# Start-up waits on constants and weights, and the drain schedule of the last attention unit, in the windowed-attention stage

A Trainium2 kernel in raw Bass, reviewed for correctness before it was run.

## The reference

~~~python
import numpy as np
import jax
import jax.numpy as jnp
def _softmax(x, axis=-1):
    return jax.nn.softmax(x, axis=axis)
def _gelu(x):
    return jax.nn.gelu(x, approximate=True)
def _silu(x):
    return jax.nn.silu(x)
def _sigmoid(x):
    return jax.nn.sigmoid(x)
def _layernorm(x, axis=-1, eps=1e-05):
    m = jnp.mean(x, axis=axis, keepdims=True)
    v = jnp.var(x, axis=axis, keepdims=True)
    return (x - m) / jnp.sqrt(v + eps)
def _scatter_add(tgt, idx, src, axis=0):
    return tgt.at[idx].add(src)
def _segment_sum(src, seg, n):
    return jax.ops.segment_sum(src, seg, n)
kernel_name = 'mk_seq_postln_d1_jaxref_r4_fe2dde'
def setup_inputs(seed: int=0):
    np.random.seed(seed)
    _w = jnp.asarray
    def _L0_attn_setup():
        import jax, jax.numpy as jnp
        import numpy as np
        import math
        NUM_HEADS = 16
        ATTN_WIDTH = 64
        key = jax.random.key(seed)
        ks = jax.random.split(key, 5)
        B, S, C, H = (2, 512, 256, 256)
        scale = 0.02
        return {'x': jax.random.normal(ks[0], (B, S, C), dtype=jnp.float32), 'Wq': jax.random.normal(ks[1], (C, H), dtype=jnp.float32) * scale, 'Wk': jax.random.normal(ks[2], (C, H), dtype=jnp.float32) * scale, 'Wv': jax.random.normal(ks[3], (C, H), dtype=jnp.float32) * scale, 'Wo': jax.random.normal(ks[4], (H, C), dtype=jnp.float32) * scale}
    _L0_attn_in = _L0_attn_setup()
    def _L0_ffn_setup():
        import jax, jax.numpy as jnp
        import numpy as np
        LATENT = 256
        LEAF_W = 64
        DEPTH = 4
        N_LEAVES = 2 ** DEPTH
        N_NODES = 2 ** DEPTH - 1
        B, S = (4, 512)
        def _fff_params(key, prefix):
            ks = jax.random.split(key, 4)
            d, h, l, n = (LATENT, LEAF_W, N_LEAVES, N_NODES)
            s_in = 1.0 / np.sqrt(d).astype(np.float32)
            s_h = 1.0 / np.sqrt(h).astype(np.float32)
            return {f'{prefix}_node_w': jax.random.normal(ks[0], (n, d), jnp.float32) * s_in, f'{prefix}_node_b': jax.random.normal(ks[1], (n,), jnp.float32) * s_in, f'{prefix}_w1': jax.random.normal(ks[2], (l, d, h), jnp.float32) * s_in, f'{prefix}_b1': jnp.zeros((l, h), jnp.float32), f'{prefix}_w2': jax.random.normal(ks[3], (l, h, d), jnp.float32) * s_h, f'{prefix}_b2': jnp.zeros((l, d), jnp.float32)}
        def _fff(x, node_w, node_b, w1, b1, w2, b2):
            Bx, Sx, D = x.shape
            xf = x.reshape(-1, D)
            N = xf.shape[0]
            cur = jnp.zeros((N,), jnp.int32)
            for _ in range(DEPTH):
                pw = node_w[cur]
                score = jnp.einsum('nd,nd->n', xf, pw) + node_b[cur]
                cur = 2 * cur + 1 + (score >= 0).astype(jnp.int32)
            leaf = cur - N_NODES
            sel = jax.nn.one_hot(leaf, N_LEAVES, dtype=xf.dtype)
            hidden_all = jax.nn.relu(jnp.einsum('nd,ldh->lnh', xf, w1) + b1[:, None, :])
            hidden = hidden_all * sel.T[:, :, None]
            out = jnp.einsum('lnh,lho->no', hidden, w2) + sel @ b2
            return out.reshape(Bx, Sx, D)
        key = jax.random.key(seed)
        kx, kq, kk, kv = jax.random.split(key, 4)
        inp = {'x': jax.random.normal(kx, (B, S, LATENT), jnp.float32)}
        inp.update(_fff_params(kq, 'q'))
        inp.update(_fff_params(kk, 'k'))
        inp.update(_fff_params(kv, 'v'))
        return inp
    _L0_ffn_in = _L0_ffn_setup()
    _d = {'L0_attn_x': _L0_attn_in['x'], 'L0_attn_Wq': _L0_attn_in['Wq'], 'L0_attn_Wk': _L0_attn_in['Wk'], 'L0_attn_Wv': _L0_attn_in['Wv'], 'L0_attn_Wo': _L0_attn_in['Wo'], 'L0_ffn_q_node_w': _L0_ffn_in['q_node_w'], 'L0_ffn_q_node_b': _L0_ffn_in['q_node_b'], 'L0_ffn_q_w1': _L0_ffn_in['q_w1'], 'L0_ffn_q_b1': _L0_ffn_in['q_b1'], 'L0_ffn_q_w2': _L0_ffn_in['q_w2'], 'L0_ffn_q_b2': _L0_ffn_in['q_b2'], 'L0_ffn_k_node_w': _L0_ffn_in['k_node_w'], 'L0_ffn_k_node_b': _L0_ffn_in['k_node_b'], 'L0_ffn_k_w1': _L0_ffn_in['k_w1'], 'L0_ffn_k_b1': _L0_ffn_in['k_b1'], 'L0_ffn_k_w2': _L0_ffn_in['k_w2'], 'L0_ffn_k_b2': _L0_ffn_in['k_b2'], 'L0_ffn_v_node_w': _L0_ffn_in['v_node_w'], 'L0_ffn_v_node_b': _L0_ffn_in['v_node_b'], 'L0_ffn_v_w1': _L0_ffn_in['v_w1'], 'L0_ffn_v_b1': _L0_ffn_in['v_b1'], 'L0_ffn_v_w2': _L0_ffn_in['v_w2'], 'L0_ffn_v_b2': _L0_ffn_in['v_b2']}
    _x0 = _d['L0_attn_x']
    _d['L0_attn_x'] = jax.random.normal(jax.random.fold_in(jax.random.key(seed), 1), (8, 1024, 256), dtype=_x0.dtype)
    del _x0
    return _d
def reference(L0_attn_x, L0_attn_Wq, L0_attn_Wk, L0_attn_Wv, L0_attn_Wo, L0_ffn_q_node_w, L0_ffn_q_node_b, L0_ffn_q_w1, L0_ffn_q_b1, L0_ffn_q_w2, L0_ffn_q_b2, L0_ffn_k_node_w, L0_ffn_k_node_b, L0_ffn_k_w1, L0_ffn_k_b1, L0_ffn_k_w2, L0_ffn_k_b2, L0_ffn_v_node_w, L0_ffn_v_node_b, L0_ffn_v_w1, L0_ffn_v_b1, L0_ffn_v_w2, L0_ffn_v_b2):
    def _L0_attn_ref(x, Wq, Wk, Wv, Wo):
        import jax, jax.numpy as jnp
        import numpy as np
        import math
        NUM_HEADS = 16
        ATTN_WIDTH = 64
        B, S, C = x.shape
        H = NUM_HEADS
        dh = Wq.shape[1] // H
        def split_heads(t):
            return t.reshape(B, S, H, dh).transpose(0, 2, 1, 3)
        q = split_heads(x @ Wq)
        k = split_heads(x @ Wk)
        v = split_heads(x @ Wv)
        scores = jnp.einsum('bhqd,bhkd->bhqk', q, k) / math.sqrt(dh)
        scores = jnp.exp(scores - jnp.max(scores, axis=-1, keepdims=True))
        i = jnp.arange(S)[:, None]
        j = jnp.arange(S)[None, :]
        d = j - i
        half = ATTN_WIDTH // 2
        mask = (d <= half - 1) & (d >= -half)
        scores = jnp.where(mask, scores, 0.0)
        weights = jax.nn.softmax(scores, axis=-1)
        out = jnp.einsum('bhqk,bhkd->bhqd', weights, v)
        out = out.transpose(0, 2, 1, 3).reshape(B, S, H * dh)
        return out @ Wo
    def _L0_ffn_ref(x, q_node_w, q_node_b, q_w1, q_b1, q_w2, q_b2, k_node_w, k_node_b, k_w1, k_b1, k_w2, k_b2, v_node_w, v_node_b, v_w1, v_b1, v_w2, v_b2):
        import jax, jax.numpy as jnp
        import numpy as np
        LATENT = 256
        LEAF_W = 64
        DEPTH = 4
        N_LEAVES = 2 ** DEPTH
        N_NODES = 2 ** DEPTH - 1
        B, S = (4, 512)
        def _fff_params(key, prefix):
            ks = jax.random.split(key, 4)
            d, h, l, n = (LATENT, LEAF_W, N_LEAVES, N_NODES)
            s_in = 1.0 / np.sqrt(d).astype(np.float32)
            s_h = 1.0 / np.sqrt(h).astype(np.float32)
            return {f'{prefix}_node_w': jax.random.normal(ks[0], (n, d), jnp.float32) * s_in, f'{prefix}_node_b': jax.random.normal(ks[1], (n,), jnp.float32) * s_in, f'{prefix}_w1': jax.random.normal(ks[2], (l, d, h), jnp.float32) * s_in, f'{prefix}_b1': jnp.zeros((l, h), jnp.float32), f'{prefix}_w2': jax.random.normal(ks[3], (l, h, d), jnp.float32) * s_h, f'{prefix}_b2': jnp.zeros((l, d), jnp.float32)}
        def _fff(x, node_w, node_b, w1, b1, w2, b2):
            Bx, Sx, D = x.shape
            xf = x.reshape(-1, D)
            N = xf.shape[0]
            cur = jnp.zeros((N,), jnp.int32)
            for _ in range(DEPTH):
                pw = node_w[cur]
                score = jnp.einsum('nd,nd->n', xf, pw) + node_b[cur]
                cur = 2 * cur + 1 + (score >= 0).astype(jnp.int32)
            leaf = cur - N_NODES
            sel = jax.nn.one_hot(leaf, N_LEAVES, dtype=xf.dtype)
            hidden_all = jax.nn.relu(jnp.einsum('nd,ldh->lnh', xf, w1) + b1[:, None, :])
            hidden = hidden_all * sel.T[:, :, None]
            out = jnp.einsum('lnh,lho->no', hidden, w2) + sel @ b2
            return out.reshape(Bx, Sx, D)
        q = _fff(x, q_node_w, q_node_b, q_w1, q_b1, q_w2, q_b2)
        k = _fff(x, k_node_w, k_node_b, k_w1, k_b1, k_w2, k_b2)
        v = _fff(x, v_node_w, v_node_b, v_w1, v_b1, v_w2, v_b2)
        scale = 1.0 / np.sqrt(LATENT).astype(np.float32)
        attn = jax.nn.softmax(jnp.einsum('bqd,bkd->bqk', q, k) * scale, axis=-1)
        return jnp.einsum('bqk,bkd->bqd', attn, v)
    x = L0_attn_x
    x = _layernorm(x + _L0_attn_ref(x, L0_attn_Wq, L0_attn_Wk, L0_attn_Wv, L0_attn_Wo), axis=-1)
    x = _layernorm(x + _L0_ffn_ref(x, L0_ffn_q_node_w, L0_ffn_q_node_b, L0_ffn_q_w1, L0_ffn_q_b1, L0_ffn_q_w2, L0_ffn_q_b2, L0_ffn_k_node_w, L0_ffn_k_node_b, L0_ffn_k_w1, L0_ffn_k_b1, L0_ffn_k_w2, L0_ffn_k_b2, L0_ffn_v_node_w, L0_ffn_v_node_b, L0_ffn_v_w1, L0_ffn_v_b1, L0_ffn_v_w2, L0_ffn_v_b2), axis=-1)
    return x
_drawn_inputs = setup_inputs
def setup_inputs(seed=0):
    import zlib
    import numpy as np
    out = dict(_drawn_inputs(seed))
    spreads = {'L0_ffn_q_b1': (0.0, 0.8),
     'L0_ffn_q_b2': (0.0, 0.8),
     'L0_ffn_k_b1': (0.0, 0.8),
     'L0_ffn_k_b2': (0.0, 0.8),
     'L0_ffn_v_b1': (0.0, 0.628),
     'L0_ffn_v_b2': (0.0, 0.324)}
    factors = {'L0_attn_Wq': 8.0,
     'L0_attn_Wk': 8.0,
     'L0_attn_Wv': 8.0,
     'L0_attn_Wo': 8.0,
     'L0_ffn_q_node_w': 4.778,
     'L0_ffn_q_node_b': 8.0,
     'L0_ffn_q_w1': 5.577,
     'L0_ffn_q_w2': 4.635,
     'L0_ffn_k_node_w': 4.694,
     'L0_ffn_k_node_b': 8.0,
     'L0_ffn_k_w1': 5.46,
     'L0_ffn_k_w2': 4.635,
     'L0_ffn_v_node_b': 4.153}
    for name, (base, spread) in spreads.items():
        noise = np.random.default_rng([zlib.crc32(name.encode()), seed]).standard_normal(out[name].shape)
        drawn = base * np.exp(spread * noise) if base else spread * noise
        out[name] = jnp.asarray(drawn.astype(out[name].dtype))
    for name, factor in factors.items():
        out[name] = (out[name] * factor).astype(out[name].dtype)
    return out
~~~

## The kernel before

This version passed the check below.

Parts that the change does not touch are left out, as marked.

~~~python
from contextlib import ExitStack
import concourse.bass as bass
from concourse import mybir
from concourse.alu_op_type import AluOpType as ALU
ACT = mybir.ActivationFunctionType
F32 = mybir.dt.float32
F32R = mybir.dt.float32r
BF16 = mybir.dt.bfloat16
P = 128
LN_EPS = 1e-5
B, S, C = 8, 1024, 256
HEADS, DH = 16, 16
WIN = 64
HALO = WIN // 2
QT = S // P
NBLK = S // WIN
GH = 8
DV = DH + 1
XPAD = HALO + S + (P - HALO)
VT = XPAD // P
KPAD = HALO + S + HALO
STEPS = GH * QT
SPLIT_ROWS = 6 * DH
ROWS = SPLIT_ROWS + 3
JOBS = {
# ... lines 26 to 28 left out
PROJ = "qkd"
WIN_LAG, TOTAL_LAG, PAIR_LAG = 9, 18, 19
EXP_LAGS = 10, 11, 12, 13
WEIGHT_LAGS = 13, 14
PV_LAGS = 15, 16
STACK_INC = 16 * 6
# ... lines 35 to 54 left out
def before(kinds, b, g, j):
    if isinstance(b, int):
        return counted(kinds, b, g, j)
    return counted(kinds, 2, g, j) + (b - 2) * (counted(kinds, 3, 0, 0) - counted(kinds, 2, 0, 0))
ALL_JOBS = "mTqkXVSO"
SPLIT_JOBS = "mTqkX"
def wait(eng, sem, value):
    if isinstance(value, int) and value <= 0:
        return
    eng.wait_ge(sem, value)
def alone(eng):
    eng.nop(nofuse=True)
def wait_alone(eng, sem, value):
    if not isinstance(value, int) or value > 0:
        eng.wait_ge(sem, value)
        alone(eng)
def window_attention(nc, x, w_q, w_k, w_v, w_o, x1):
    with ExitStack() as ctx:
        def sb(name, shape, dt=F32):
            return ctx.enter_context(nc.sbuf_tensor(name, shape, dt))
        def psum(name, shape):
            return ctx.enter_context(nc.psum_tensor(name, shape, F32))
        def sem(name):
            return ctx.enter_context(nc.semaphore(name))
# ... lines 79 to 95 left out
        above = sb("above", [P, 4, S // 2])
        row_max = [sb(f"row_max{g}", [P, STEPS]) for g in (0, 1)]
        m_parts = sb("m_parts", [STEPS, 3, P], BF16)
        m_rest = sb("m_rest", [STEPS, P])
        v_tiles = sb("v_tiles", [P, VT, HEADS, DV])
        v_win = [sb(f"v_win{g}", [P, NBLK, GH, DV]) for g in (0, 1)]
# ... lines 102 to 119 left out
        s_w = sem("weights_loaded")
        s_const = sem("constants_step")
        s_whi = sem("weights_hi")
        s_wlo = sem("weights_lo")
        s_x = sem("x_loaded")
        s_xres = sem("x_res_loaded")
# ... lines 126 to 150 left out
        s_att = sem("attention_pair")
        s_vsum1 = sem("v_sum_copied")
        s_vwin = [sem(f"v_win_loaded{g}") for g in (0, 1)]
        s_stats = sem("stats_ready")
        s_mv = sem("mean_var_ready")
        s_veps = sem("var_eps_ready")
        s_rstd = sem("rstd_ready")
        s_norm = sem("x1_ready")
        s_store = sem("x1_stored")
        block = ctx.enter_context(nc.Block())
        def x_tiles(t, b):
            return t[bass.ds(b, 1), :, :].rearrange("o (t p) c -> p (o t) c", p=P)
        def batches(eng, unit):
            unit(-1, 0)
            unit(-1, 1)
            unit(0, 0)
            unit(0, 1)
            unit(1, 0)
            unit(1, 1)
            with eng.Fori(2, B - 1) as b:
                unit(b, 0)
                unit(b, 1)
            unit(B - 1, 0)
            unit(B - 1, 1)
            unit(B, 0)
            unit(B, 1)
        def has(b, lo, hi):
            return (lo <= b < hi) if isinstance(b, int) else lo <= 2 and hi > 6
        def has_scores(b):
            return not isinstance(b, int) or 0 <= b < B
        def job_at(step, lag):
            s = step - 1 - lag
            return s // 4 if s >= 0 and s % 4 == 0 else None
        def jobs(b, g, step, lag):
            j = job_at(step, lag)
            if j is not None and j < len(JOBS[g]):
                name = JOBS[g][j]
                bb = b if isinstance(b, int) else 2
                if present(name[0], bb, g):
                    yield j, name[0], int(name[1:] or 0)
        def late(b, g, step, lag):
            u = 2 * b + g
            for age in (2, 1):
                if isinstance(b, int) and not 0 <= u - age < 2 * B:
                    continue
                for h in range(GH):
                    if QT * h + lag == step + STEPS * (age - 1):
                        yield u - age, (g - age) % 2, h
        @block.sync
        def _(sp):
            for i, w in enumerate((w_q, w_k, w_v, w_o)):
                sp.dma_start(w_raw[:, i], w.rearrange("(a p) n -> p a n", p=P)).then_inc(s_w, 16)
            wait_alone(sp, s_const, 17)
            def unit(b, g):
                u = 2 * b + g
                if not isinstance(b, int) or 1 <= u <= 2 * B:
                    wait_alone(sp, s_mparts, u)
                    for part in range(3):
                        row = SPLIT_ROWS + part
                        sp.dma_start(q_stack[1 - g][row:row + 1, :, :],
                                     m_parts[:, part, :]).then_inc(s_mrow, 16)
                if g == 0 and has(b, -1, 0):
                    sp.dma_start(x_in[:], x_tiles(x, 0)).then_inc(s_x, 16)
                if g == 0 and has(b, 2, B + 1):
                    store(b - 2)
                    wait_alone(sp, s_store, 16 * (b - 1))
                if g == 0 and has(b, 0, B - 1):
                    wait_alone(sp, s_jmm, before(ALL_JOBS, b, 0, 0))
                    sp.dma_start(x_in[:], x_tiles(x, b + 1)).then_inc(s_x, 16)
                if g == 1 and has(b, 0, B):
                    values(b, 1)
                if g == 1 and isinstance(b, int) and b == B:
                    residual(b)
                for h in range(GH):
                    if g == 1 and h == 0 and has(b, 1, B):
                        residual(b)
                    if g == 0 and h == 6 and has(b, 0, B):
                        values(b, 0)
                    if not isinstance(b, int) or 0 <= u + 1 < 2 * B:
                        load_stack(b, g, h)
            def residual(b):
                wait_alone(sp, s_jmm, before(ALL_JOBS, b, 1, JOBS[1].index("X3") + 1))
                sp.dma_start(y[:], x_tiles(x, b - 1)).then_inc(s_xres, 16)
            def values(b, g):
                wait_alone(sp, s_jdone, before(ALL_JOBS, b, 0, JOBS[0].index("V4")) + 1)
                wait_alone(sp, s_pv, GH * (2 * b + g - 1))
                hs = slice(GH * g, GH * g + GH)
                sp.dma_start(v_win[g][:, 0::2], v_tiles[:, 0:VT - 1, hs]).then_inc(s_vwin[g], 16)
                sp.dma_start(v_win[g][0:64, 1::2], v_tiles[64:P, 0:VT - 1, hs]).then_inc(s_vwin[g], 16)
                sp.dma_start(v_win[g][64:P, 1::2], v_tiles[0:64, 1:VT, hs]).then_inc(s_vwin[g], 16)
            def load_stack(b, g, h):
                u = 2 * b + g
                n = 1 - g
                if h == 0:
                    wait_alone(sp, s_parts, 5 * (u + 2))
                    wait_alone(sp, s_twice, 5 * (u + 2))
                wait_alone(sp, s_win, GH * (u - 1) + h + 1)
                wait_alone(sp, s_diff, STEPS * u + QT * (h + 1))
                rows = slice(DH * h, DH * h + DH)
                half = SPLIT_ROWS // 2
                for parts, stack, cols in ((q_parts, q_stack[n], slice(0, S)),
                                           (k_parts, k_stack[n], slice(HALO, HALO + S)),
                                           (d_parts, d_stack, slice(0, S // 2))):
                    if parts is q_parts:
                        sources = parts[rows, 1:4, :], parts[rows, 0:3, :]
                    else:
                        sources = parts[rows, 0:1, :].to_broadcast([DH, 3, parts.shape[2]]), parts[rows, 1:4, :]
                    for i, src in enumerate(sources):
# ... lines 259 to 266 left out
        def _(pool):
            n = 0
            def const(ins):
                nonlocal n
                n += 1
                ins.then_inc(s_const, 1)
            const(nc.gpsimd.memset(ident[:], 0.0))
            const(nc.gpsimd.memset(window[:], 1.0))
            pool.wait_ge(s_const, 2)
            const(nc.gpsimd.affine_select(out=ident[:], in_=ident[:], compare_op=ALU.not_equal, fill=1.0,
                                          base=0, pattern=[[-1, P]], channel_multiplier=1))
            const(nc.gpsimd.affine_select(out=window[:], in_=window[:], compare_op=ALU.is_ge, fill=0.0,
                                          base=0, pattern=[[-1, WIN]], channel_multiplier=1))
            pool.wait_ge(s_const, 4)
            const(nc.gpsimd.affine_select(out=window[:], in_=window[:], compare_op=ALU.is_ge, fill=0.0,
                                          base=WIN - 1, pattern=[[1, WIN]], channel_multiplier=-1))
            const(nc.gpsimd.memset(ones[:], 1.0))
            const(nc.gpsimd.memset(neg_half[:], -0.5))
            for g in (0, 1):
                const(nc.gpsimd.memset(k_stack[g][0:ROWS, :, 0:HALO], 0.0))
                const(nc.gpsimd.memset(k_stack[g][0:ROWS, :, HALO + S:KPAD], 0.0))
            pool.wait_ge(s_const, 11)
            for g in (0, 1):
                const(nc.gpsimd.memset(k_stack[g][SPLIT_ROWS:ROWS, :, HALO:HALO + S], 1.0))
            pool.wait_ge(s_const, 13)
            const(nc.gpsimd.memset(v_tiles[:, :, :, DH:DV], 1.0))
            pool.wait_ge(s_const, 14)
            const(nc.gpsimd.memset(v_tiles[0:HALO, 0, :, DH:DV], 0.0))
            pool.wait_ge(s_const, 15)
            const(nc.gpsimd.memset(v_tiles[HALO:64, VT - 1, :, DH:DV], 0.0))
            assert n == 16
            pool.wait_ge(s_const, 16)
            nc.gpsimd.memset(v_tiles[64:P, VT - 1, :, DH:DV], 0.0).then_inc(s_const, 1)
            def unit(b, g):
                u = 2 * b + g
                if g == 0 and has(b, 2, B + 1):
                    spread(b - 2)
                for s in range(STEPS):
                    for j, kind, i in jobs(b, g, s, 3):
                        if kind == "m":
                            pool.wait_ge(s_jdone, before(ALL_JOBS, b, g, j) + 1)
                            wait(pool, s_mrow, 48 * (u - 1))
                            alone(pool)
                            nc.gpsimd.tensor_copy(m_parts[:, 1, :], m_rest[:]).then_inc(s_mmid, 1)
                            pool.wait_ge(s_mmid, u)
                            nc.gpsimd.tensor_tensor(m_parts[:, 2, :], m_rest[:], m_parts[:, 1, :],
                                                    ALU.subtract).then_inc(s_mparts, 1)
                        if kind in PROJ:
                            k = before(PROJ, b, g, j)
                            parts = {"q": q_parts, "k": k_parts, "d": d_parts}[kind]
                            low = 3 if kind == "q" else 1
                            cols = slice(512 * i, 512 * i + 512)
                            pool.wait_ge(s_mid, k + 1)
                            nc.gpsimd.tensor_tensor(parts[:, low, cols], rest[:], parts[:, 2, cols],
                                                    ALU.subtract).then_inc(s_parts, 1)
                    for w, o, h in late(b, g, s, PAIR_LAG):
                        if h % 2:
                            pair(b, g, w, h // 2)
                    if s == QT * (GH - 1) + PAIR_LAG - STEPS and g == 1 and has(b, 0, B):
                        pool.wait_ge(s_jdone, before(ALL_JOBS, b, 1, 0))
                        wait(pool, s_tot, 2 * GH * b)
                        alone(pool)
                        nc.gpsimd.tensor_copy(v_sum[1][:], v_sum[0][:, GH:HEADS, :]).then_inc(s_vsum1, 1)
            def pair(b, g, w, p):
                k = 4 * w + p
                pool.wait_ge(s_inv, k + 1)
                if p == 0:
                    wait(pool, s_jdone, before(ALL_JOBS, b, g, JOBS[g].index("T1") + 1))
                t = total[:, p % 2].rearrange("p (a q) d -> p a q d", a=2)
                r = inv[:, p % 2].rearrange("p (a q) -> p a q", a=2).unsqueeze(3).to_broadcast([P, 2, QT, DH])
                dst = att[:, :, 32 * p:32 * p + 32].rearrange("p q (a d) -> p a q d", a=2)
                for a in (0, 1):
                    ins = nc.gpsimd.tensor_tensor(dst[:, a], t[:, a, :, 0:DH], r[:, a], ALU.mult)
                ins.then_inc(s_att, 1)
            def spread(b):
                pool.wait_ge(s_mv, QT * (b + 1))
                alone(pool)
                nc.gpsimd.tensor_scalar(var_eps[:], mean_var[:, :, 1], LN_EPS, None, ALU.add).then_inc(s_veps, 1)
                pool.wait_ge(s_veps, b + 1)
                nc.gpsimd.tensor_tensor(rstd[:], var_eps[:], neg_half[:], ALU.pow).then_inc(s_rstd, 1)
            batches(pool, unit)
            spread(B - 1)
        @block.tensor
        def _(pe):
            pe.wait_ge(s_const, 17)
            pe.wait_ge(s_wlo, 4)
            pe.wait_ge(s_whi, 4)
            def three(out, l_hi, l_lo, r_hi, r_lo, first, last):
                for n, (l, r) in enumerate(((l_hi, r_hi), (l_lo, r_hi), (l_hi, r_lo))):
                    ins = nc.tensor.matmul(out, l, r, start=first and n == 0, stop=last and n == 2)
                return ins
            def job(b, g, j, kind, i, part):
                u = 2 * b + g
                if part == 0:
                    wait(pe, s_jdone, before(ALL_JOBS, b, g, j))
                    if JOBS[g][j - 1] == "d0":
                        wait(pe, s_kdiff, before("d", b, g, j))
                    if kind == "m":
                        pe.wait_ge(s_max, STEPS * u)
                        alone(pe)
                    if kind == "T":
                        pe.wait_ge(s_att, 4 * (u - 1))
                    if kind == "X":
                        pe.wait_ge(s_x, 16 * (b + 2))
                if kind == "m" and part == 1:
                    ins = nc.tensor.transpose(p_job[0:64, 0:P], row_max[1 - g][:], ident[:])
                if kind == "T":
                    for q in (2 * part, 2 * part + 1):
                        ins = nc.tensor.transpose(p_job[:, P * q:P * q + P], att[:, 4 * i + q, :], ident[:])
                if kind == "X":
                    c, half = i // 2, i % 2
                    for q in (2 * part, 2 * part + 1):
                        ins = nc.tensor.transpose(p_job[:, P * q:P * q + P],
                                                  x_in[:, 4 * half + q, P * c:P * c + P], ident[:])
                if kind in "qk":
                    w, c = PROJ.index(kind), part
                    m = slice(P * (1 - g), P * (1 - g) + P)
                    cols = slice(HALO + 512 * i, HALO + 512 * i + 512)
                    ins = three(p_job[:], w_hi[:, w, c, m], w_lo[:, w, c, m],
                                xt_hi[:, c, cols], xt_lo[:, c, cols], c == 0, c == 1)
                if kind == "V" and (i < VT // 2 or part == 1):
                    t = 2 * i + (part if i < VT // 2 else 0)
                    for c in (0, 1):
                        cols = slice(P * t, P * t + P)
                        ins = three(p_job[:, C * (t % 2):C * (t % 2) + C], xt_hi[:, c, cols],
                                    xt_lo[:, c, cols], w_hi[:, 2, c, :], w_lo[:, 2, c, :], c == 0, c == 1)
                if kind == "S" and part == 1:
                    for t in range(VT):
                        ins = nc.tensor.matmul(p_job[:, 0:C].rearrange("p (h d) -> p h d", d=DH),
                                               ones[:].to_broadcast([P, P]),
                                               v_tiles[:, t, :, 0:DH], start=t == 0, stop=t == VT - 1)
                if kind == "O":
                    q = 2 * i + part
                    for c in (0, 1):
                        cols = slice(P * q, P * q + P)
                        ins = three(p_job[:, C * (q % 2):C * (q % 2) + C], at_hi[:, c, cols],
                                    at_lo[:, c, cols], w_hi[:, 3, c, :], w_lo[:, 3, c, :], c == 0, c == 1)
                if part == 1:
                    ins.then_inc(s_jmm, 1)
            def unit(b, g):
                cur = has_scores(b)
                u = 2 * b + g
                for s in range(STEPS):
                    if cur:
                        if s == 0:
                            scores(u, g, 0, s_diff)
                        if s + 1 < STEPS:
                            scores(u, g, s + 1, s_diff)
                        scores(u, g, s, s_half)
                    for part in (0, 1):
                        for j, kind, i in jobs(b, g, s, part):
                            if kind != "d":
                                job(b, g, j, kind, i, part)
                    for w, o, hh in late(b, g, s, WIN_LAG):
                        window_scores(w, o, hh)
                    for part in (0, 1):
                        for w, o, hh in late(b, g, s, PV_LAGS[part]):
                            weighted_values(w, o, hh, part)
            def scores(u, g, s, which):
                h, q = s // QT, s % QT
                k = STEPS * u + s
                qs = q_stack[g][0:SPLIT_ROWS, h, P * q:P * q + P]
                if which is s_diff:
                    if q == 0:
                        pe.wait_ge(s_stack[h], STACK_INC * (u + 1))
                    wait(pe, s_above, k - 1)
                    nc.tensor.matmul(p_diff[s % 2][:], qs, d_stack[0:SPLIT_ROWS, h, :],
                                     start=True, stop=True).then_inc(s_diff, 1)
                else:
                    wait(pe, s_max, k - 1)
                    nc.tensor.matmul(p_half[s % 2][:], qs,
                                     k_stack[g][0:SPLIT_ROWS, h, HALO + S // 2:HALO + S],
                                     start=True, stop=True).then_inc(s_half, 1)
            def window_scores(w, o, h):
                k = GH * w + h
                if h == 0:
                    pe.wait_ge(s_mrow, 48 * (w + 1))
                wait(pe, s_ww, 2 * k)
                for i in range(NBLK):
                    cols = slice(WIN * i, WIN * i + WIN)
                    ins = nc.tensor.matmul(p_win[:, cols], k_stack[o][0:ROWS, h, WIN * i:WIN * i + P],
                                           q_stack[o][0:ROWS, h, cols], start=True, stop=True)
                ins.then_inc(s_win, 1)
            def weighted_values(w, o, h, part):
                k = GH * w + h
                pe.wait_ge(s_ww, 2 * k + part + 1)
                if h == 0:
                    pe.wait_ge(s_vwin[o], 24 * (w - o) + 48)
# ... lines 455 to 464 left out
        def _(act):
            act.wait_ge(s_w, 64)
            for w in range(4):
                nc.scalar.activation(w_hi[:, w], w_raw[:, w], ACT.Copy).then_inc(s_whi, 1)
            def job(b, g, j, kind, i):
                u = 2 * b + g
# ... lines 471 to 484 left out
                if kind in PROJ:
# ... lines 486 to 488 left out
                    parts = {"q": q_parts, "k": k_parts}[kind]
                    nc.scalar.activation(parts[:, int(kind == "q"), 512 * i:512 * i + 512], p_job[:],
                                         ACT.Copy).then_inc(s_jact, 1)
                    if kind == "k" and i == 0:
# ... lines 493 to 502 left out
            def unit(b, g):
                cur = has_scores(b)
                u = 2 * b + g
                for s in range(STEPS):
                    if cur:
                        k = STEPS * u + s
                        act.wait_ge(s_diff, k + 1)
                        wait(act, s_max, k - 3)
# ... lines 511 to 514 left out
                    for j, kind, i in jobs(b, g, s, 4):
                        if kind in PROJ:
                            if kind == "d":
                                act.wait_ge(s_drest, before("d", b, g, j) + 1)
                            else:
                                act.wait_ge(s_jdone, before(ALL_JOBS, b, g, j) + 1)
                            parts = {"q": q_parts, "k": k_parts, "d": d_parts}[kind]
# ... lines 522 to 526 left out
            def exponential(k, again, bank):
                cols = slice(512 * bank, 512 * bank + 512)
                if again:
                    act.wait_ge(s_e1, 2 * k + bank + 1)
                    nc.scalar.activation(p_win[:, cols], p_win[:, cols], ACT.Exp).then_inc(s_e2, 1)
                else:
                    act.wait_ge(s_win, k + 1)
                    nc.scalar.activation(p_win[:, cols], p_win[:, cols], ACT.Exp, scale=DH ** -0.5).then_inc(s_e1, 1)
            batches(act, unit)
        @block.vector
        def _(dve):
# ... lines 538 to 542 left out
            for w in range(4):
                dve.wait_ge(s_whi, w + 1)
                nc.vector.tensor_tensor(w_lo[:, w], w_raw[:, w], w_hi[:, w].bitcast(F32),
                                        ALU.subtract).then_inc(s_wlo, 1)
            def job(b, g, j, kind, i):
                u = 2 * b + g
# ... lines 549 to 552 left out
                elif kind in SPLIT_JOBS:
                    dve.wait_ge(s_jact, before(SPLIT_JOBS, b, g, j) + 1)
                else:
                    dve.wait_ge(s_jmm, before(ALL_JOBS, b, g, j) + 1)
                if kind == "m":
# ... lines 558 to 569 left out
                if kind in "qk":
# ... lines 571 to 573 left out
                    parts = {"q": q_parts, "k": k_parts}[kind]
                    nc.vector.tensor_tensor(rest[:], p_job[:], parts[:, int(kind == "q"), 512 * i:512 * i + 512],
                                            ALU.subtract).then_inc(s_jdone, 1)
                    if kind == "k" and i == 1:
# ... lines 578 to 599 left out
            def unit(b, g):
                cur = has_scores(b)
                u = 2 * b + g
                for s in range(STEPS):
                    h, q = s // QT, s % QT
                    if cur:
                        k = STEPS * u + s
                        dve.wait_ge(s_above, k + 1)
                        dve.wait_ge(s_half, k + 1)
                        alone(dve)
                        nc.vector.tensor_tensor_reduce(
                            out=above[:, s % 4], in0=p_half[s % 2][:], in1=above[:, s % 4], scale=1.0, scalar=-3.0e38,
                            op0=ALU.add, op1=ALU.max, accum_out=row_max[g][:, s:s + 1]).then_inc(s_max, 1)
                    if g == 0 and has(b, 2, B + 1) and 1 <= s <= QT:
                        normalise(b - 2, s - 1)
                    for j, kind, i in jobs(b, g, s, 2):
                        if kind != "V":
                            job(b, g, j, kind, i)
                    for j, kind, i in jobs(b, g, s, 4):
                        if kind in PROJ:
                            dve.wait_ge(s_mid, before(PROJ, b, g, j) + 1)
                            parts = {"q": q_parts, "k": k_parts, "d": d_parts}[kind]
                            copy, of = (0, 1) if kind == "q" else (3, 2)
                            cols = slice(512 * i, 512 * i + 512)
                            nc.vector.tensor_copy(parts[:, copy, cols], parts[:, of, cols]).then_inc(s_twice, 1)
# ... lines 625 to 664 left out
NETS = 3
LEAVES, LEAF_W = 16, 64
HID = LEAVES * LEAF_W
MT = HID // P
NODES = LEAVES - 1
NODE_PAD = 16
SEL = 2 * LEAVES
FAR = 1.0e30
HALF = S // 2
ITEMS = [(n, t) for n in range(NETS) for t in (0, 1)]
R_JOBS = ["x0", "x1", "x2", "x3", "n0", "s0", "s1"]
R_AT = {2: 0, 3: 1, 4: 2, 5: 3, 6: 4, 8: 5, 9: 6}
A_STEPS = QT + 2
SET_STEPS = 7 + 2 * NETS
BIAS_STEPS = 2 + 13
def leaf_attention(nc, x1, nets, out):
    with ExitStack() as ctx:
        def sb(name, shape, dt=F32):
            return ctx.enter_context(nc.sbuf_tensor(name, shape, dt))
        def psum(name, shape):
            return ctx.enter_context(nc.psum_tensor(name, shape, F32))
        def sem(name):
            return ctx.enter_context(nc.semaphore(name))
# ... lines 688 to 750 left out
        s_wl = [sem(f"weights_piece_loaded{i}") for i in (0, 1)]
        s_whi = sem("weights_piece_hi")
        s_wlo = sem("weights_piece_lo")
        s_bias = sem("bias_step")
        s_xl = [sem(f"x1_tiles_loaded{i}") for i in (0, 1)]
# ... lines 756 to 783 left out
        NR = len(R_JOBS)
        NI = len(ITEMS)
        TREE = 9
# ... lines 787 to 795 left out
        def _(sp):
# ... lines 797 to 808 left out
            def piece(k):
                n, part = k // 4, k % 4
                w1, w2 = nets[n][2], nets[n][4]
                wait(sp, s_wlo, k - 1)
                if part < 2:
                    src = w1[:, P * part:P * part + P, :].rearrange("l p h -> p l h")
                else:
                    rows = w2.rearrange("l h c -> (l h) c").rearrange("(m p) c -> p m c", p=P)
                    src = rows[:, 4 * (part - 2):4 * (part - 2) + 4, :]
# ... lines 818 to 878 left out
        def _(pe):
# ... lines 880 to 884 left out
            def route(b, r):
                kind, i = R_JOBS[r][0], int(R_JOBS[r][1])
                pe.wait_ge(s_rdone, 1 + NR * b + r)
                alone(pe)
# ... lines 889 to 910 left out
            def first_layer(b, i, m):
                n, t = ITEMS[i]
                if i == 0 and m < 2:
                    wait(pe, s_plo, 2 * QT * b)
                else:
                    pe.wait_ge(s_hlo, MT * (NI * b + i) + m - 1)
                rows = slice(SEL * n, SEL * n + SEL)
# ... lines 918 to 925 left out
            def second_layer(b, i, m):
# ... lines 927 to 929 left out
                if m == 0:
                    if i >= 2:
                        pe.wait_ge(s_olo, NI * b + i - 1)
                    else:
                        wait(pe, s_ex, QT * b)
                pe.wait_ge(s_hlo, MT * (NI * b + i) + m + 1)
                alone(pe)
                for d in range(2 if n < 2 else 4):
                    if n < 2:
                        o = bank[:, HALF * d:HALF * d + HALF]
# ... lines 940 to 943 left out
                        ins = three(o, w2_hi[:, n, m, chan], w2_lo[:, n, m, chan], hid_hi[:, m, :],
                                    hid_lo[:, m, :], False, m == MT - 1)
                    else:
                        o = bank[:, C * d:C * d + C]
                        tok = slice(P * d, P * d + P)
# ... lines 949 to 955 left out
            def scores(b, k):
                if k < 2:
                    pe.wait_ge(s_olo, NI * (b + 1))
                else:
                    pe.wait_ge(s_ex, QT * b + k - 1)
                for half in (0, 1):
# ... lines 962 to 967 left out
            def transposes(b, k):
                pe.wait_ge(s_ex, QT * b + k + 1)
                alone(pe)
                for j in (0, 1):
                    if k == 0:
                        pe.wait_ge(s_hlo, MT * NI * (b + 1))
                    else:
                        pe.wait_ge(s_plo, 2 * (QT * b + k) + j - 1)
                    alone(pe)
# ... lines 977 to 996 left out
            def batch(b, more):
                pe.wait_ge(s_rdone, 1 + NR * (b + 1))
                alone(pe)
                start = isinstance(b, int) and b == 0
                if start:
                    pe.wait_ge(s_wlo, 2)
                for m in range(MT):
                    first_layer(b, 0, m)
                for i in range(NI):
                    if start:
                        pe.wait_ge(s_wlo, 4 * ITEMS[i][0] + 4)
                    if start and i + 1 < NI:
                        pe.wait_ge(s_wlo, 4 * ITEMS[i + 1][0] + 2)
                    for m in range(MT):
                        second_layer(b, i, m)
# ... lines 1012 to 1024 left out
        def _(act):
# ... lines 1026 to 1031 left out
            def route(b, r):
                kind, i = R_JOBS[r][0], int(R_JOBS[r][1])
                if kind == "n":
                    return
                act.wait_ge(s_rmm, 1 + NR * b + r + 1)
                if kind == "x":
                    nc.scalar.activation(xt_hi[:, :, 2 * P * i:2 * P * i + 2 * P],
                                         p_route[:].rearrange("p (c n) -> p c n", c=2), ACT.Copy).then_inc(s_ract, 1)
                else:
                    nc.scalar.activation(sel_t[:, 4 * P * i:4 * P * i + 4 * P], p_route[0:NETS * SEL, :],
                                         ACT.Copy).then_inc(s_rdone, 1)
            def piece(k):
                n, part = k // 4, k % 4
                act.wait_ge(s_wl[k % 2], 16 * (k // 2 + 1))
                if part < 2:
                    dst = w1_hi[:, n, part, :]
                else:
                    dst = w2_hi[:, n, 4 * (part - 2):4 * (part - 2) + 4, :].rearrange("p m c -> p (m c)")
                nc.scalar.activation(dst, stage[:, k % 2], ACT.Copy).then_inc(s_whi, 1)
            def hidden(b, i, m):
                act.wait_ge(s_h1, MT * (NI * b + i) + m + 1)
# ... lines 1053 to 1061 left out
            def batch(b, more):
                start = isinstance(b, int) and b == 0
                for m in range(MT):
                    hidden(b, 0, m)
                for i in range(NI):
                    n, t = ITEMS[i]
                    for m in range(MT):
                        if start and t == 0 and n < 2 and m % 2 == 1:
                            piece(4 * (n + 1) + m // 2)
                        if m == MT - 1:
                            act.wait_ge(s_l2, NI * b + i + 1)
                            if n < 2:
                                nc.scalar.activation(qk_hi[:, n, :, HALF * t:HALF * t + HALF],
                                                     p_pair[i % 2][:].rearrange("p (d n) -> p d n", d=2),
                                                     ACT.Copy).then_inc(s_ohi, 1)
                            else:
                                nc.scalar.activation(val_hi[:, 4 * t:4 * t + 4, :].rearrange("p t c -> p (t c)"),
                                                     p_pair[i % 2][:], ACT.Copy).then_inc(s_ohi, 1)
# ... lines 1080 to 1098 left out
        def _(dve):
            dve.wait_ge(s_bias, 2)
            dve.wait_ge(s_set, SET_STEPS)
            done = 2
            def step(ins):
                nonlocal done
                done += 1
                ins.then_inc(s_bias, 1)
                dve.wait_ge(s_bias, done)
            step(nc.vector.tensor_reduce(row_hi[:], is_hi[:], mybir.AxisListType.X, ALU.add))
            step(nc.vector.tensor_reduce(row_lo[:], is_lo[:], mybir.AxisListType.X, ALU.add))
            step(nc.vector.tensor_tensor(is_any[:], is_hi[:], is_lo[:], ALU.add))
            step(nc.vector.tensor_scalar(far[:], is_hi[:], row_hi[:], FAR, ALU.subtract, ALU.mult))
            step(nc.vector.tensor_tensor(b1_lo[:], b1_raw[:], b1_hi[:].bitcast(F32), ALU.subtract))
            step(nc.vector.tensor_scalar(b1_lo[:], b1_lo[:], row_lo[:], None, ALU.mult))
            step(nc.vector.scalar_tensor_tensor(b1_val[:], b1_hi[:].bitcast(F32), row_hi[:], b1_lo[:],
                                                ALU.mult, ALU.add))
            step(nc.vector.tensor_tensor(bias1[:],
                                         b1_val[:].unsqueeze(1).to_broadcast([NETS * SEL, LEAVES, LEAF_W]),
                                         is_any[:].unsqueeze(2).to_broadcast([NETS * SEL, LEAVES, LEAF_W]), ALU.mult))
            step(nc.vector.tensor_tensor(bias1[:], bias1[:].bitcast(F32),
                                         far[:].unsqueeze(2).to_broadcast([NETS * SEL, LEAVES, LEAF_W]), ALU.add))
            step(nc.vector.tensor_tensor(b2_lo[:], b2_raw[:], b2_hi[:].bitcast(F32), ALU.subtract))
            step(nc.vector.tensor_scalar(b2_lo[:], b2_lo[:], row_lo[:], None, ALU.mult))
            step(nc.vector.scalar_tensor_tensor(bias2[:], b2_hi[:].bitcast(F32), row_hi[:], b2_lo[:], ALU.mult, ALU.add))
            step(nc.vector.tensor_scalar(node_b[:], node_b[:], -1.0, None, ALU.mult))
            assert done == BIAS_STEPS
# ... lines 1126 to 1165 left out
            def piece(k):
                n, part = k // 4, k % 4
                dve.wait_ge(s_whi, k + 1)
                if part < 2:
                    hi, lo = w1_hi[:, n, part, :], w1_lo[:, n, part, :]
                else:
                    ms = slice(4 * (part - 2), 4 * (part - 2) + 4)
                    hi, lo = (w[:, n, ms, :].rearrange("p m c -> p (m c)") for w in (w2_hi, w2_lo))
                nc.vector.tensor_tensor(lo, stage[:, k % 2], hi.bitcast(F32), ALU.subtract).then_inc(s_wlo, 1)
            def hidden(b, i, m):
                dve.wait_ge(s_hhi, MT * (NI * b + i) + m + 1)
# ... lines 1177 to 1252 left out
def kernel(**inputs):
# ... lines 1254 to 1258 left out
    for name in _IN1 + _IN2:
        a = np.ascontiguousarray(inputs[name])
        arrays[f"in_{name}"] = a
        aps[name] = nc.dram_tensor(f"in_{name}", a.shape, mybir.dt.from_np(a.dtype), kind="ExternalInput").ap()
    x1 = nc.dram_tensor("x1", (B, S, C), F32).ap()
    out = nc.dram_tensor("out_0", (B, S, C), F32, kind="ExternalOutput").ap()
# ... lines 1265 to 1268 left out
~~~

## The change

The change shortens both ends of the windowed-attention stage. At the start, the sync queue loads the first x tiles without waiting for every constant, and TensorE waits at first only for the identity matrix; the weight waits move to the unit that first projects with them. At the end, the value matmuls, totals and pair products of the last window unit run three steps later, so that the next head's window scores go ahead of them on TensorE when no full-row scores remain to fill the gaps.

~~~diff
--- before.py
+++ after.py
@@ -192,18 +192,20 @@
             u = 2 * b + g
             for age in (2, 1):
                 if isinstance(b, int) and not 0 <= u - age < 2 * B:
                     continue
+                drain = 3 if isinstance(b, int) and u - age == 2 * B - 1 and lag >= PV_LAGS[0] else 0
                 for h in range(GH):
-                    if QT * h + lag == step + STEPS * (age - 1):
+                    if QT * h + lag + drain == step + STEPS * (age - 1):
                         yield u - age, (g - age) % 2, h
         @block.sync
         def _(sp):
             for i, w in enumerate((w_q, w_k, w_v, w_o)):
                 sp.dma_start(w_raw[:, i], w.rearrange("(a p) n -> p a n", p=P)).then_inc(s_w, 16)
-            wait_alone(sp, s_const, 17)
             def unit(b, g):
                 u = 2 * b + g
+                if g == 1 and has(b, -1, 0):
+                    wait_alone(sp, s_const, 17)
                 if not isinstance(b, int) or 1 <= u <= 2 * B:
                     wait_alone(sp, s_mparts, u)
                     for part in range(3):
                         row = SPLIT_ROWS + part
@@ -347,11 +349,9 @@
             batches(pool, unit)
             spread(B - 1)
         @block.tensor
         def _(pe):
-            pe.wait_ge(s_const, 17)
-            pe.wait_ge(s_wlo, 4)
-            pe.wait_ge(s_whi, 4)
+            pe.wait_ge(s_const, 3)
             def three(out, l_hi, l_lo, r_hi, r_lo, first, last):
                 for n, (l, r) in enumerate(((l_hi, r_hi), (l_lo, r_hi), (l_hi, r_lo))):
                     ins = nc.tensor.matmul(out, l, r, start=first and n == 0, stop=last and n == 2)
                 return ins
@@ -405,8 +405,11 @@
                     ins.then_inc(s_jmm, 1)
             def unit(b, g):
                 cur = has_scores(b)
                 u = 2 * b + g
+                if g == 1 and has(b, -1, 0):
+                    pe.wait_ge(s_wlo, 4)
+                    pe.wait_ge(s_whi, 4)
                 for s in range(STEPS):
                     if cur:
                         if s == 0:
                             scores(u, g, 0, s_diff)
~~~

## The check

The check is the build for the chip, then a run in the instruction-level simulator with its race detector on. The run must end, and the outputs must be finite and agree with the reference within bounds. The ways it can end:

A. it passes
B. a data race: two accesses to the same memory (SBUF, PSUM or DRAM) that nothing orders, a PSUM bank conflict among them
C. a semaphore race: a wait that different increments can meet, or an increment or clear that is not ordered with a wait and can change what the wait sees
D. deadlock or hang: instructions wait on each other for ever, whether the build finds the cycle, the simulator stops, or the run times out
E. NaN or inf turns up in an output or on the way
F. wrong values: finite, but they differ from the reference by more than the check allows
G. a read of memory that was never written or still holds another tile's data, or an access out of bounds
H. the build refuses the kernel: no space, an operand or instruction that the hardware rules do not allow, or a check of the builder such as low-precision accumulation
I. the chip stops the program with an error

## The review, before the run

**Start-up, sync queue.** For `unit(-1, 0)` every branch but the x load is false: `load_stack` needs `0 <= u + 1`, and u is -2. Only the `x_in` DMA now precedes the wait, and no constant memset touches `x_in`. In `unit(-1, 1)` the wait for 17 comes before the first `load_stack`. The DMA writes into `k_stack` therefore stay ordered after the Pool memsets, and `values` comes later still.

**Start-up, TensorE.** `pe.wait_ge(s_const, 3)` must mean that `ident` is finished.
- The increments are memset ident (1), memset window (2), select ident (3) and select window (4).
- All come from Pool, in queue order. The base already relies on in-order Pool completion: in `pair` only the second multiply increments `s_att`.
- The base also has intermediate waits on increments in flight: `dve.wait_ge(s_whi, w + 1)` against four back-to-back activations. Value 3 is unambiguous.

**Other constants that TensorE reads.** `ones` (job S), the halo columns and the rows of ones in `k_stack` lost their direct wait. All are read from unit (0,0) on. There step 0 issues `scores(u, g, 0, s_diff)`, which waits `s_stack[0]`. Those DMAs were issued after the sync queue saw 17, so the order is transitive. `window` on VectorE follows through `s_win` and the exponentials.

**Weights.** `s_parts` is expected at `5 * (u + 2)`, so the first projection set belongs to u = -1, that is `unit(-1, 1)`. The moved waits stand at the head of that unit. Earlier jobs can only be X transposes, which need `ident` and `s_x`. With a loop register, `has(b, -1, 0)` is false.

**Drain, trip count.** Only w = 15 is shifted, in units (8,0) and (8,1).
- Value matmuls move to 8h+18 and 8h+19, totals to 8h+21, pairs to 8h+22.
- Head 6 gives 66 and 67, steps 2 and 3 of unit (8,1). Head 7 gives 74 and 75 (steps 10, 11), total 77 (step 13), pair 78 (step 14).
- Each event matches exactly one (unit, age). All engines use the same `late`, so no increment is lost or repeated.
- `pair` uses b and g only for p = 0, at step 30 of the same unit as before.

**Deadlock at T.** In unit (8,1) job T waits `s_att` for 4·16 = 64, which needs head 7's value matmul at step 11. T0 runs on TensorE at step 4j+1. Job m must be j = 0 or 1 because window scores at step 9 need its row. Index 2 (step 9) would now deadlock; index 3 (step 13) is safe, with VectorE's T0 at 15 after the total at 13. In the base the last pair is at step 11, so a T0 at step 9 would have deadlocked every unit that has both scores and job T: VectorE's step 10 waits `s_half`, which TensorE issues only after its step 9. Index 3 or later is much likelier, but `JOBS` is not shown.

**Least trusted place: the weight buffer that the value matmuls read.** Formerly the values of h (15, 16) preceded the window scores of h+1 (17) on TensorE, whose matmuls complete in program order (the Trainium skill, "TensorE: Matmul & The Clock Gate"). Hence `s_win` of h+1 also covered the values of h. Now 17 comes before 18 and 19.

VectorE writes the weights of h+1 at 8h+21 and 8h+22, and the total of h lands on 8h+21 too. A single buffer needs an explicit `s_pv` wait, or the total placed first in the step. Two buffers would be safe, since the values of h-1 (8h+10, 8h+11) still precede. That code is not shown. The style favours an explicit wait: `wait(pe, s_ww, 2 * k)` in `window_scores` was redundant in the base and was kept. With such a wait there is no cycle, because the values of h need only earlier weights and totals.

**p_win.** `wait(pe, s_ww, 2 * k)` still protects it, and is now the wait that does the work.

**v_win, v_sum.** Neither is reloaded after w = 15.

**Numerics and shapes.** Unchanged.

Chances: A 0.70, B 0.15, C 0.02, D 0.08, E 0.01, F 0.02, G 0.01, H 0.01, I 0.00.

Forecast: A.

## The result

The version failed with a data race.

~~~text
RaceCondition: Serialization hazard (Pool instruction with Q7 core 0 writing SBUF partitions 64-79 then Pool instruction with Q7 core 4 writing SBUF partitions 64-79): the earlier instruction is Pool instruction #22 and engine Pool is only synchronized with Pool instructions through #21 when the current instruction issues; two Q7 cores both reading, or both writing, the same 16 SBUF partitions at the same time can corrupt data and hang the Pool engine (seen on trn2 hardware). Make the Pool engine wait for the earlier instruction's completion before it issues the current one.
Earlier instruction:
I-966 :  PL Memset wait:S[constants_step]>=16 out=[dt.float32@v_tiles_set+158864:[[2448, 64], [17, 16]]] mode=Const constant=0  update:S[constants_step]++1
Current instruction:
I-968 :  PL TensorTensor wait:S[proj_mid]>=1 out=[dt.bfloat16@q_parts_set+3072:[[4096, 128], [1, 512]]] in=[dt.float32@rest_set:[[512, 128], [1, 512]], dt.bfloat16@q_parts_set+2048:[[4096, 128], [1, 512]]] op=AluOpType.subtract  update:S[proj_parts]++1
~~~

## The repair

A later version passed the same check. Against the failing version:

~~~diff
--- before.py
+++ after.py
@@ -293,18 +293,19 @@
             pool.wait_ge(s_const, 13)
             const(nc.gpsimd.memset(v_tiles[:, :, :, DH:DV], 1.0))
             pool.wait_ge(s_const, 14)
             const(nc.gpsimd.memset(v_tiles[0:HALO, 0, :, DH:DV], 0.0))
             pool.wait_ge(s_const, 15)
             const(nc.gpsimd.memset(v_tiles[HALO:64, VT - 1, :, DH:DV], 0.0))
             assert n == 16
             pool.wait_ge(s_const, 16)
             nc.gpsimd.memset(v_tiles[64:P, VT - 1, :, DH:DV], 0.0).then_inc(s_const, 1)
+            pool.wait_ge(s_const, 17)
             def unit(b, g):
                 u = 2 * b + g
                 if g == 0 and has(b, 2, B + 1):
                     spread(b - 2)
                 for s in range(STEPS):
                     for j, kind, i in jobs(b, g, s, 3):
                         if kind == "m":
                             pool.wait_ge(s_jdone, before(ALL_JOBS, b, g, j) + 1)
                             wait(pool, s_mrow, 48 * (u - 1))
~~~

## Why

**The two instructions.** I-966 is the last set-up memset, `v_tiles[64:P, VT - 1, :, DH:DV]`. `v_tiles` has 9·16·17 = 2448 elements per partition. The offset 158864 is 64·2448 + 2192, and 2192 = 8·272 + 16, which is partition 64, tile 8, column `DH`.

I-968 is the first projection split on Pool, for `q` with `i = 0`. It writes `q_parts` at 3072 = 3·1024, the slot chosen by `low = 3 if kind == "q"`. It waits `pool.wait_ge(s_mid, k + 1)` with k = 0.

**The hazard.** The two outputs share no byte. The tool objects to two Q7 cores working in the same 16 partitions. Its message has core 0 writing partitions 64-79 for a memset that starts at 64, so cores count from an instruction's first partition. For the 128-partition TensorTensor, partitions 64-79 belong to core 4.

The memset covers 64 partitions, which is four cores' worth, so core 4 has no share of it to finish first. The Trainium skill's "GPSIMD Engine Reference" states that consecutive Pool instructions are no barrier between cores.

**What ordered them before.** Pool waited for 16 of its own increments and never for the 17th. That explains "only synchronized with Pool instructions through #21": the wait on 16 covers everything before #22. The 17th increment used to reach Pool by a detour. TensorE waited `pe.wait_ge(s_const, 17)`, and TensorE's work feeds the scalar and vector steps that lead to `s_mid`. The sync queue's `wait_alone(sp, s_const, 17)` before the x load gave the same order a second time, through `s_x`.

The change removed both paths. The x load now precedes the sync wait, TensorE waits only for 3, and the weight waits moved to `unit(-1, 1)` say nothing about `s_const`. The sync wait in `unit(-1, 1)` guards that queue's later DMAs, and the path to the first `s_mid` does not run through them. By this reading, keeping either old wait would have kept the order (not run).

**The repair.** The single added line, `pool.wait_ge(s_const, 17)` after the last memset, makes Pool wait for that memset's completion before any unit work. It states directly the order that was implied before, so it cures the fault. It also covers every later Pool instruction, not just I-968.

The repair contains no other line. The version with it passed, so the early x load, the reduced TensorE wait, the moved weight waits and the three-step drain shift all stand under this check.

**Not settled.** The lines of the scalar and vector engines between the projection matmul and `s_mid` are partly left out. That none of them waits for the 17th constant is known from the tool's message, not from those lines. Whether the two instructions really overlapped in simulated time is not shown; the report is about missing order.

## On a chip

It could do harm: the tool's message says that two Q7 cores writing the same 16 partitions at once can corrupt data and hang the Pool engine, and that this was seen on trn2 hardware. The Trainium skill's "GPSIMD Engine Reference" supports the overlap, since it says a core starts the next Pool instruction when its own share is done, but the harm it measures is stale reads. No chip run of this kernel is shown, and how often the small memset would still be running when `s_mid` arrives is open.

## The review in hindsight

The review chose A and gave B 0.15, but for another place: the weight buffer in the drain. The repaired version keeps the drain shift and passed, so that suspicion was not a fault in this check.

The step that fell short is the survey headed "Other constants that TensorE reads". It asked who reads the constants. It did not ask which later instruction depended on the removed wait of 17, and Pool itself was one. "All come from Pool, in queue order" was said of the wait for 3, which the repaired version keeps; it does not order the last memset against Pool's unit work.

The support from `pair` does not carry over to the last memset and the unit work. Both of its multiplies span the same 128 partitions, so each core stays on its own partitions. The last memset starts at 64.

The printed set-up showed the rule. `pool.wait_ge(s_const, 11)` separates the halo columns of `k_stack` from `k_stack[g][SPLIT_ROWS:ROWS, :, HALO:HALO + S]`, which share no byte. `pool.wait_ge(s_const, 13)` separates `k_stack` from `v_tiles`. In both cases the start partition changes, between 0 and 96. The final memset starts at 64, the next Pool work starts at 0, and no Pool wait on 17 stood between them. Following `s_mid` back to the x load would have met no such wait in the printed lines either.

## What to carry to other kernels

When a wait is removed or moved later, trace every order that passed through it, including the order back to the engine that makes the increment. On Pool, check instructions with no completion wait between them that start at different partitions, even when they touch different tensors: by its message here, the checker counts Q7 cores from the first partition and wants a completion wait when two cores both read, or both write, the same 16 partitions. The last instruction of a set-up sequence deserves a wait on its own engine, because an order borrowed from another engine's start-up wait can disappear when that start-up is shortened.
